# A change to a kernel

A Trainium2 kernel in raw Bass. Each change is traced through the code before it is run; then its result is given, and at the end why.

## The inputs

From the reference program:

~~~python
kernel_name = 'mk_sandwich_d2_jaxref_r8_917bb6'
~~~

The reference program's inputs, by name, type and shape:

~~~text
L0_attn_x: float32 [2, 1024, 256]
L0_attn_wq_codes: float32 [256, 2048]
L0_attn_wq_scales: float32 [8, 2048]
L0_attn_bq: float32 [2048]
L0_attn_wk_codes: float32 [256, 2048]
L0_attn_wk_scales: float32 [8, 2048]
L0_attn_bk: float32 [2048]
L0_attn_wv_codes: float32 [256, 2048]
L0_attn_wv_scales: float32 [8, 2048]
L0_attn_bv: float32 [2048]
L0_attn_wo_codes: float32 [2048, 256]
L0_attn_wo_scales: float32 [64, 256]
L0_attn_bo: float32 [256]
L0_ffn_gate_w: float32 [704, 256]
L0_ffn_up_w: float32 [704, 256]
L0_ffn_down_w: float32 [256, 704]
L0_ffn_gate_s: float32 [704]
L0_ffn_up_s: float32 [704]
L0_ffn_down_s: float32 [256]
L1_attn_w_attn: float32 [256, 768]
L1_attn_b_attn: float32 [768]
L1_attn_w_proj: float32 [256, 256]
L1_attn_b_proj: float32 [256]
L1_ffn_gate_w: float32 [16, 256]
L1_ffn_Wg: float32 [16, 256, 128]
L1_ffn_Wu: float32 [16, 256, 128]
L1_ffn_Wd: float32 [16, 128, 256]
L1_ffn_sWg: float32 [256, 256]
L1_ffn_sWu: float32 [256, 256]
L1_ffn_sWd: float32 [256, 256]
~~~

## The kernel

This version passes the check below. Parts that the changes do not touch are left out, as marked.

~~~python
from contextlib import ExitStack
import concourse.bass as bass
from concourse import mybir
F32 = mybir.dt.float32
F32R = mybir.dt.float32r
BF16 = mybir.dt.bfloat16
ALU = mybir.AluOpType
ACT = mybir.ActivationFunctionType
AX = mybir.AxisListType
P = 128
BATCH, SEQ, C = 2, 1024, 256
TOK = BATCH * SEQ
TT = TOK // P
KC = C // P
NB = 512
GT = NB // P
# ... lines 17 to 28 left out
class Count:
    def __init__(self, sem, base=0):
        self.sem, self.base, self.n = sem, base, 0
    def inc(self, ins):
        ins.then_inc(self.sem, 1)
        self.n += 1
    def wait(self, eng):
        eng.wait_ge(self.sem, self.base + self.n)
# ... lines 37 to 41 left out
class Stage:
    def __init__(self, nc, ctx, name):
        self.nc, self.ctx, self.name = nc, ctx, name
    def sb(self, n, shape, dt=F32):
        return self.ctx.enter_context(self.nc.sbuf_tensor(f"{self.name}_{n}", shape, dt))
    def halves(self, n, shape):
        return [self.sb(f"{n}_{h}", shape, F32R) for h in ("hi", "lo")]
    def sem(self, n):
        return self.ctx.enter_context(self.nc.semaphore(f"{self.name}_{n}"))
# ... lines 51 to 55 left out
def project(nc, out, stationary, moving):
    for kt in range(KC):
        ins = three_passes(nc, out, stationary(kt), moving(kt), start=kt == 0, stop=kt == KC - 1)
# ... lines 59 to 64 left out
def run_block(nc, *programs):
    with nc.Block() as block:
        @block.sync
        def _(sp):
# ... lines 69 to 71 left out
        def _(pool):
# ... lines 73 to 75 left out
        def _(pe):
# ... lines 77 to 79 left out
        def _(act):
# ... lines 81 to 83 left out
        def _(dve):
            for p in programs:
                p.vector(dve)
class Norm:
    groups = TT // GT
    sizes = dict(stats=TT * 6, mean_var=TT * 2, power=GT, veps=TT, neg_mean=TT, rstd=TT, offset=TT)
    def __init__(self, nc, ctx, k, name, *, x=None, load=False, out=None, bank=0, room, ahead=0):
        self.nc, self.k, self.x, self.load, self.out, self.bank = nc, k, x, load or x is None, out, bank
        self.ahead, self.meanwhile = ahead, nothing
        self.done = dict(gpsimd=ahead, scalar=ahead, vector=ahead)
        self.scalings = 0
        self.lag = 0 if x is None else 2
        st = Stage(nc, ctx, name)
# ... lines 97 to 104 left out
        self.loaded = [st.sem(f"loaded{g}") for g in range(self.groups if self.load else 0)]
        self.own, self.power_set, self.pool_own = (st.sem(n) for n in ("own", "power_set", "pool_own"))
        if x is not None:
            self.acc_stats, self.acc_ready, self.acc_normed = (st.sem(n) for n in ("acc_stats", "acc_ready", "acc_normed"))
        if out is None:
            self.x_stats, self.x_ready, self.x_normed = (st.sem(n) for n in ("x_stats", "x_ready", "x_normed"))
            self.turned, self.hi_done, self.lo_done = (st.sem(n) for n in ("turned", "hi_done", "lo_done"))
        else:
            self.x_final, self.stored = st.sem("x_final"), st.sem("stored")
# ... lines 114 to 121 left out
    def sync(self, sp):
        if self.load:
            for g in range(self.ahead, self.groups):
# ... lines 125 to 131 left out
    def last_groups(self):
        return range(max(self.ahead, self.groups - self.lag), self.groups)
# ... lines 134 to 141 left out
    def early_gpsimd(self, pool, g):
        if self.x is not None:
            self.scale_and_offset(pool, g, self.acc_stats, self.acc_ready)
        if g >= self.ahead + self.lag:
# ... lines 146 to 152 left out
    def gpsimd(self, pool):
        if not self.done["gpsimd"]:
            self.prepare(pool)
        for g in range(self.done["gpsimd"], self.groups):
# ... lines 157 to 170 left out
    def normalise(self, src, g, done):
# ... lines 172 to 174 left out
        ins.then_inc(done, 1)
# ... lines 176 to 189 left out
    def early_vector(self, dve, g):
        if self.x is not None:
            self.statistics(dve, self.k.acc, g, self.acc_stats)
        if g >= self.ahead + self.lag:
            self.add_up(dve, g - self.lag)
    def early_scalar(self, act, g):
# ... lines 196 to 198 left out
        if g >= self.ahead + self.lag:
# ... lines 200 to 206 left out
    def take_hi(self, act, g):
        if self.out is None:
            act.wait_ge(self.turned, g + 1)
            self.nc.scalar.activation(self.k.xT[0][:, :, g * NB:(g + 1) * NB], self.banks(g), ACT.Copy).then_inc(self.hi_done, 1)
    def take_lo(self, dve, g):
        if self.out is None:
            dve.wait_ge(self.hi_done, g + 1)
            hi, lo = (h[:, :, g * NB:(g + 1) * NB] for h in self.k.xT)
            self.nc.vector.tensor_tensor(lo, self.banks(g), hi.bitcast(F32), ALU.subtract).then_inc(self.lo_done, 1)
    def turn(self, pe, g):
# ... lines 217 to 219 left out
        for kt in range(KC):
            for j, t in enumerate(self.tiles(g)):
                ins = self.nc.tensor.transpose(self.banks(g)[:, kt, j * P:(j + 1) * P],
                                               self.k.acc[:, t, kt * P:(kt + 1) * P], self.k.ident[:])
        ins.then_inc(self.turned, 1)
    def tensor(self, pe):
        if self.out is None:
            for g in range(self.groups):
                if g and g == self.ahead:
                    self.meanwhile(pe)
                self.turn(pe, g)
    def rest_of_acc(self, dve):
        for g in range(self.done["vector"], self.groups):
            self.early_vector(dve, g)
        self.done["vector"] = self.groups
    def rest(self):
        return Program(nothing, nothing, nothing, self.rest_of_acc, nothing)
    def scalar(self, act):
        for g in range(self.ahead):
            self.take_hi(act, g)
        for g in range(self.done["scalar"], self.groups):
# ... lines 241 to 243 left out
        for g in range(self.ahead, self.groups):
            self.take_hi(act, g)
    def vector(self, dve):
        for g in range(self.ahead):
            self.take_lo(dve, g)
        for g in range(self.done["vector"], self.groups):
# ... lines 250 to 252 left out
        for g in range(self.ahead, self.groups):
            self.take_lo(dve, g)
HP = 2
WQKV = 3 * KC * HP * D0
WO = HP * C
ST = SEQ // P
QG = ST // GT
def attention0_stage(nc, k, name, ins, after):
# ... lines 261 to 263 left out
    qk_uses, v_uses = HP * 2 * SEQ // NB, ST * HP * D0 // NB
    uses = qk_uses + 2 * tiles
    passes = H0 // HP
    scale_rows = FP4_BLOCK
    with ExitStack() as ctx:
        st = Stage(nc, ctx, name)
# ... lines 270 to 276 left out
        bias_o_in, ident_in = st.sem("bias_o_in"), st.sem("ident_in")
# ... lines 278 to 282 left out
        prob = st.sb("prob", [P, 2, SEQ])
        v_whole = scales[:, 0:2 * NB].rearrange("p (a n) -> p a n", a=2)
        norm = Norm(nc, ctx, k, "norm0", room=prob[:, 0, :])
        bias_o = prob[:, 1, 0:C]
        probT = st.halves("probT", [P, 2, ST, NB])
        o = st.halves("o", [P, NB])
# ... lines 289 to 291 left out
        landed, staged_free, w_ready, wo_ready = (st.sem(n) for n in ("landed", "staged_free", "w_ready", "wo_ready"))
        ring_full, ring_hi, ring_free = (st.sem(n) for n in ("ring_full", "ring_hi", "ring_free"))
        scale_set = st.sem("scale_set")
        v_full, v_taken, v_hi_done, v_done = (st.sem(n) for n in ("v_full", "v_taken", "v_hi_done", "v_done"))
        score_full, max_ready, exp_done = (st.sem(n) for n in ("score_full", "max_ready", "exp_done"))
        o_full, o_hi_done, o_done = (st.sem(n) for n in ("o_full", "o_hi_done", "o_done"))
        out_full, out_done, own, split = (st.sem(n) for n in ("out_full", "out_done", "own", "split"))
# ... lines 299 to 306 left out
        def qk_chunk(n):
            return n // (SEQ // NB) % 2, n // (2 * SEQ // NB), n % (SEQ // NB)
        OUT_AT = (2, 4)
        NORM_ACC_DVE, NORM_ACC_ACT, NORM_X_DVE, NORM_X_ACT = (2, 4), (9, 10), (11, 12), (13, 14)
        def halves(eng, projections, attend, begin_norm=None):
            projections(0, 0, first=True)
            with eng.Fori(0, passes - 1) as m:
# ... lines 314 to 316 left out
            attend(passes - 1, 0)
            projections(passes - 1, 1)
            attend(passes - 1, 1, begin_norm)
        @block.sync
        def _(sp):
# ... lines 322 to 345 left out
            with sp.Fori(0, passes) as m:
                sp.wait_ge(staged_free, m + 1)
                load(m)
            sp.wait_ge(staged_free, passes + 1)
            for g in range(after.ahead):
# ... lines 351 to 353 left out
        def _(pool):
            pool.nop().then_inc(staged_free, 1)
# ... lines 356 to 359 left out
            for _ in range(2):
                pool.nop().then_inc(v_done, 1)
# ... lines 362 to 394 left out
            with pool.Fori(0, passes - 1) as m:
# ... lines 396 to 398 left out
                pool.nop().then_inc(staged_free, 1)
                split_weights(m + 1)
            pool.wait_ge(wo_ready, passes)
            pool.nop().then_inc(staged_free, 1)
            v_lo(passes - 1)
            after.prepare(pool)
            for g in range(after.ahead):
                after.early_gpsimd(pool, g)
            for g in range(after.ahead):
                after.scale_x(pool, g)
            after.early_gpsimd(pool, after.ahead)
            after.done["gpsimd"] = after.ahead + 1
        @block.tensor
        def _(pe):
# ... lines 413 to 415 left out
            def project_qk(half, b, some):
                for n in some:
                    which, head, c = qk_chunk(n)
                    cols = slice(head * D0, (head + 1) * D0)
                    tokens = slice(b * SEQ + c * NB, b * SEQ + (c + 1) * NB)
# ... lines 421 to 424 left out
                    project(nc, qk_bank(n), lambda kt: [h[:, which, kt, cols] for h in w],
                            lambda kt: [h[:, kt, tokens] for h in k.xT]).then_inc(ring_full, 1)
            def project_v(half, b, n):
# ... lines 428 to 431 left out
                for j in range(2):
                    t = b * ST + 2 * n + j
                    mm = project(nc, v_bank(n)[:, j * HP * D0:(j + 1) * HP * D0],
                                 lambda kt: [h[:, kt, t * P:(t + 1) * P] for h in k.xT],
                                 lambda kt: [h[:, 2, kt, :] for h in w])
                mm.then_inc(v_full, 1)
            def score(half, i):
                head, t = i // ST, i % ST
                pe.wait_ge(exp_done, half * tiles + i + 1)
                for c in range(SEQ // NB):
                    mm = three_passes(nc, scores(i)[:, c, :], [h[:, head, t * P:(t + 1) * P] for h in q],
                                      [h[:, head, c * NB:(c + 1) * NB] for h in key])
                mm.then_inc(score_full, 1)
            def turn(half, i):
                pe.wait_ge(exp_done, half * tiles + i + 3)
                for half_tile in range(2):
                    use = turn_use(i, half_tile)
                    take_ring(half, use)
                    for j in range(GT):
                        kt = half_tile * GT + j
                        mm = nc.tensor.transpose(ring(use)[:, j * P:(j + 1) * P], prob[:, i % 2, kt * P:(kt + 1) * P], k.ident[:])
                    mm.then_inc(ring_full, 1)
            def weighted_v(half, g, part):
                head = g // QG
                if part == 0:
                    pe.wait_ge(ring_free, half * uses + turn_use((g + 1) * GT - 1, 1) + 3)
                    if g == groups - 1:
                        pe.wait_ge(exp_done, half * tiles + tiles - 1 + 2)
# ... lines 460 to 464 left out
                for kt in range(part * n, (part + 1) * n):
                    mm = three_passes(nc, o_bank(g), [h[:, kt, head * D0:(head + 1) * D0] for h in v],
                                      [h[:, g % 2, kt, :] for h in probT], start=kt == 0, stop=kt == ST - 1)
                if part == GT - 1:
                    mm.then_inc(o_full, 1)
            def output(half, g, part):
# ... lines 471 to 474 left out
                for j in range(2):
                    t = part * 2 + j
                    mm = three_passes(nc, out_bank[:, j * C:(j + 1) * C], [h[:, t * P:(t + 1) * P] for h in o],
                                      [h[:, g // QG, :] for h in wo])
                mm.then_inc(out_full, 1)
# ... lines 480 to 520 left out
            for part in range(2):
                output(passes * BATCH - 1, groups - 1, part)
        @block.scalar
        def _(act):
            for _ in range(2):
                act.nop().then_inc(exp_done, 1)
            norm.scalar(act)
            def exp(half, i):
# ... lines 529 to 531 left out
                nc.scalar.activation(prob[:, i % 2, :], scores(i).rearrange("p a b -> p (a b)"), ACT.Exp,
                                     bias=neg_max[:, i % 2:i % 2 + 1],
                                     accum_out=total[:, i:i + 1]).then_inc(exp_done, 1)
            def projections(m, b, first=False):
                half = m * BATCH + b
                for n in range(qk_uses):
                    which, head, c = qk_chunk(n)
                    act.wait_ge(ring_full, half * uses + n + 1)
                    nc.scalar.activation((q, key)[which][0][:, head, c * NB:(c + 1) * NB], qk_bank(n), ACT.Identity,
# ... lines 541 to 543 left out
            def attend(m, b, beside=None):
                half = m * BATCH + b
                for i in range(tiles):
                    g, j = i // GT, i % GT
                    for half_tile in range(2):
                        use = turn_use(i, half_tile)
                        act.wait_ge(ring_full, half * uses + use + 1)
                        nc.scalar.activation(
                            probT[0][:, g % 2, half_tile * GT:(half_tile + 1) * GT, j * P:(j + 1) * P],
# ... lines 553 to 567 left out
            def begin_norm(i):
                if i in NORM_ACC_ACT:
                    after.early_scalar(act, NORM_ACC_ACT.index(i))
                if i in NORM_X_ACT:
                    after.normalise_x(act, NORM_X_ACT.index(i))
            halves(act, projections, attend, begin_norm)
            after.early_scalar(act, after.ahead)
            after.done["scalar"] = after.ahead + 1
        @block.vector
        def _(dve):
            for _ in range(2):
                dve.nop().then_inc(ring_free, 1)
            dve.nop().then_inc(o_done, 1)
            dve.nop().then_inc(out_done, 1)
# ... lines 582 to 605 left out
            def projections(m, b, first=False):
                half = m * BATCH + b
                for n in range(qk_uses):
                    if not first and n in OUT_AT:
                        add_up(half - 1, (b - 1) % BATCH, groups - 1, OUT_AT.index(n))
# ... lines 611 to 614 left out
                    to = [h[:, head, c * NB:(c + 1) * NB] for h in (q, key)[which]]
# ... lines 616 to 618 left out
            def attend(m, b, beside=None):
                half = m * BATCH + b
                for i in range(tiles):
# ... lines 622 to 624 left out
                    for half_tile in range(2):
                        use = turn_use(i, half_tile)
                        dve.wait_ge(ring_hi, half * uses + use + 1)
                        to = [h[:, g % 2, half_tile * GT:(half_tile + 1) * GT, j * P:(j + 1) * P] for h in probT]
# ... lines 629 to 646 left out
            def begin_norm(i):
                if i in NORM_ACC_DVE:
                    dve.wait_ge(out_done, (passes * BATCH - 1) * groups * 2 + 1)
                    after.early_vector(dve, NORM_ACC_DVE.index(i))
                if i in NORM_X_DVE:
                    after.add_up(dve, NORM_X_DVE.index(i))
            halves(dve, projections, attend, begin_norm)
            dve.wait_ge(out_done, passes * BATCH * groups * 2 - 1)
            after.early_vector(dve, after.ahead)
            after.done["vector"] = after.ahead + 1
            for part in range(2):
                add_up(passes * BATCH - 1, BATCH - 1, groups - 1, part)
def mlp_stage(nc, ctx, k, name, w_dram, n_chunks, before, after, *, hidden_scales=None, out_scale=None, weigh=None,
# ... lines 660 to 662 left out
    per_chunk = TOK // NB
    pair = 2 * per_chunk
    last = n_chunks // 2 - 1
    st = Stage(nc, ctx, name)
    staged = st.sb("staged", [P, 2, cols])
    w_hi, w_lo = st.halves("w", [P, 2, cols])
    gate_act = st.sb("gate_act", [P, 2, NB])
    hidden = st.sb("hidden", [P, 2, NB])
    hid_hi, hid_lo = st.halves("hid", [P, 2, NB])
    landed = [st.sem(f"landed{n}") for n in range(2)]
    staged_free, hi_split, w_ready = (st.sem(n) for n in ("staged_free", "hi_split", "w_ready"))
    gate_full, up_full, silu_done, prod_done = (st.sem(n) for n in ("gate_full", "up_full", "silu_done", "prod_done"))
    hi_done, lo_done, down_full, acc_done = (st.sem(n) for n in ("hi_done", "lo_done", "down_full", "acc_done"))
    if hidden_scales is not None:
        scales = st.sb("scales", [P, 2, n_chunks])
        gate_scale = st.sb("gate_scale", [P, 2])
        scales_in, scale_set = st.sem("scales_in"), st.sem("scale_set")
    if out_scale is not None:
        row = st.sb("row", [P, C])
        row_in, scaled = st.sem("row_in"), st.sem("scaled")
# ... lines 683 to 697 left out
    def gate_up(pe, m, s):
        e, c = s // per_chunk % 2, s % per_chunk
        step = m * pair + s
        tokens = slice(c * NB, (c + 1) * NB)
        if c == 0:
            pe.wait_ge(w_ready, m * 2 + s // per_chunk + 1)
        x = lambda kt: [h[:, kt, tokens] for h in k.xT]
        pe.wait_ge(before.lo_done, c + 1)
        pe.wait_ge(silu_done, step + 1)
        project(nc, gate_bank(s), lambda kt: [w[:, e, kt * IM:(kt + 1) * IM] for w in (w_hi, w_lo)],
                x).then_inc(gate_full, 1)
        pe.wait_ge(prod_done, step + 1)
        project(nc, up_bank(s), lambda kt: [w[:, e, cols_up + kt * IM:cols_up + (kt + 1) * IM]
# ... lines 711 to 741 left out
    def first_banks(act):
        for _ in range(2):
            act.nop().then_inc(silu_done, 1)
    def scalar(act):
# ... lines 746 to 767 left out
        after.done["scalar"] = per_chunk - 1
    def gpsimd(pool):
        for _ in range(2):
            pool.nop().then_inc(lo_done, 1)
# ... lines 772 to 783 left out
        after.done["gpsimd"] = per_chunk - 1
    def split_weights(dve, m, e):
# ... lines 786 to 795 left out
        dve.nop().then_inc(staged_free, 1)
    def first_weights(dve):
        for _ in range(2):
            dve.nop().then_inc(prod_done, 1)
        for _ in range(4):
            dve.nop().then_inc(acc_done, 1)
# ... lines 802 to 804 left out
    def vector(dve):
# ... lines 806 to 853 left out
        after.done["vector"] = per_chunk
    if early_steps:
        before.meanwhile = first_steps
    return Program(first_loads, nothing, first_banks, first_weights, nothing), Program(sync, tensor, scalar, vector, gpsimd)
def route_stage(nc, ctx, k, name, router_dram, weigh, before):
    st = Stage(nc, ctx, name)
# ... lines 860 to 866 left out
    landed, own, r_ready, logits_full, score_ready = (
        st.sem(n) for n in ("landed", "own", "r_ready", "logits_full", "score_ready"))
    def sync(sp):
        sp.dma_start(router[:], router_dram).then_inc(landed, 16)
    def logits(pe, tiles):
        for t in tiles:
            if t % GT == 0:
                pe.wait_ge(before.lo_done, t // GT + 1)
            ins = project(nc, k.psum[:, 0, t * N_EXPERT:(t + 1) * N_EXPERT],
                          lambda kt: [h[:, kt, t * P:(t + 1) * P] for h in k.xT],
                          lambda kt: [r[:, kt, :] for r in (r_hi, r_lo)])
        return ins
    ahead = before.ahead * GT
    def first_logits(pe):
        pe.wait_ge(r_ready, 1)
        logits(pe, range(ahead))
    before.meanwhile = first_logits
    def tensor(pe):
        logits(pe, range(ahead, TT)).then_inc(logits_full, 1)
# ... lines 886 to 910 left out
        link.step(dve, nc.vector.tensor_scalar(rest[:], rest[:], 0.0, None, ALU.is_lt))
        link.step(dve, nc.vector.tensor_tensor(rest[:], rest[:], score[:], ALU.mult))
        link.step(dve, nc.vector.tensor_tensor(weigh[:, N_SHARED * TT:].rearrange("p (e t) -> p t e", t=TT), rest[:],
                                               factor[:].unsqueeze(2).broadcast_to([P, TT, N_EXPERT]), ALU.mult))
    return (Program(sync, nothing, nothing, vector, nothing), Program(nothing, tensor, scalar, nothing, nothing),
            (find_best, take_best, sum_best, weigh_best))
HG = 4
HEAD_ROWS = P // HG
STACK = 64
N_SHIFT = 2 * GT
def attention1_stage(nc, k, name, ins, before, after):
    passes = H1 // HG
    chunks = SEQ // NB
    pairs = HG // 2
    half_steps = [(c, kt, h) for c in range(chunks) for kt in range((c + 1) * GT) for h in range(HG)]
    half_pieces = [(c, t, part, 2 * pair + i) for c in range(chunks) for pair in range(pairs)
                   for t in range(c * GT, (c + 1) * GT) for part in range(c + 1) for i in range(2)]
    assert len(half_steps) == len(half_pieces)
    HALF = len(half_steps)
    PASS = BATCH * HALF
    STEPS, HALVES = passes * PASS, passes * BATCH
    LEAD_SCORES, LEAD_MAX, FIRST = 3, 40, 16
    chunk_start = [half_steps.index((c, 0, 0)) for c in range(chunks)] + [HALF]
    stack_jobs = [(c, pair, which) for c in range(chunks) for pair in range(pairs) for which in range(2)]
    N_STACK = len(stack_jobs)
    PROJ_STEPS, STACK_STEPS = (0, 16), (3, 4, 7, 9, 20, 22, 35, 38)
    PROLOGUE_USES = chunks + N_STACK
    V_USES = TT * C // NB
    V_STEPS = range(2 - LEAD_MAX, 2 - LEAD_MAX + 4 * V_USES, 4)
    SCORE_BANKS, PROBS = 3, 6
    def misc_jobs(g):
        half, r = g // HALF, g % HALF
        jobs = []
        for c in range(chunks):
            of = (g + LEAD_MAX - 2) // HALF
            if (g + LEAD_MAX - 2) % HALF == chunk_start[c + 1] % HALF:
                of -= int(c == chunks - 1)
                if 0 <= of < HALVES:
                    jobs.append(("maxima", of, c))
        if g in V_STEPS:
            jobs.append(("v", 0, V_STEPS.index(g)))
        if g >= 0 and r in PROJ_STEPS and half + 1 < HALVES:
            jobs.append(("project", half + 1, PROJ_STEPS.index(r)))
# ... lines 954 to 960 stand in the diff
    first_use, uses = {}, PROLOGUE_USES
    for g in range(-LEAD_MAX, STEPS + FIRST):
        first_use[g] = uses
        uses += len(misc_jobs(g))
# ... lines 965 to 974 stand in the diff
        with eng.Fori(0, passes - 1) as m:
            for g in range(FIRST, FIRST + PASS):
                step(m, g)
        for g in range(STEPS - PASS + FIRST, STEPS + FIRST):
            step(0, g)
    with ExitStack() as ctx:
        st = Stage(nc, ctx, name)
        w_in = st.sb("w_in", [P, KC * P])
        w = st.halves("w", [P, KC, P])
        wv = st.halves("wv", [P, KC, C])
        wp = st.halves("wp", [P, passes, C])
        bias_in, bias = st.sb("bias_in", [P, 1]), st.sb("bias", [P, 1])
        to_stack = st.sb("to_stack", [P, 2 * 2 * pairs, P], F32R)
        one = st.sb("one", [P, 1])
        masks = st.sb("masks", [P, 2, P], BF16)
        ident_b = st.sb("ident_b", [P, P], BF16)
        tile_rows = st.sb("tile_rows", [P, GT, P])
        sum_rows = st.sb("sum_rows", [P, HG])
        q = [[st.sb(f"q_{b}{h}", [P, SEQ], F32R) for h in range(HG)] for b in range(BATCH)]
        key = [[st.sb(f"key_{b}{h}", [P, SEQ], F32R) for h in range(HG)] for b in range(BATCH)]
        qk = st.halves("qk", [P, chunks, NB])
        v_all = st.sb("v_all", [P, TT, C])
        v = [st.sb(f"v_{b}", [P, ST, HG, 2 * D1]) for b in range(BATCH)]
        peaks = st.sb("peaks", [P, 2, HALF])
        peak = st.sb("peak", [P, HG, GT])
        shift = st.sb("shift", [P, HG, STACK + N_SHIFT])
        probT = st.sb("probT", [P, PROBS, NB])
        o = st.sb("o", [P, chunks, NB])
        over_sum = st.sb("over_sum", [P, GT * HG])
        wide = st.sb("wide", [P, GT * HG, HEAD_ROWS])
        factor = wide[:].rearrange("p a b -> p (a b)")
        y = st.halves("y", [P, NB])
        wv_in, early = factor, probT[:].rearrange("p a b -> p (a b)")
        wp_in = early[:, 0:passes * C]
        bias_v = early[:, passes * C:(passes + 1) * C]
        bias_y = early[:, (passes + 2) * C:(passes + 3) * C]
        masks_in = early[:, (passes + 1) * C:(passes + 2) * C].rearrange("p (a b) -> p a b", b=P)
        to_stack_in = early[:, (passes + 3) * C:(passes + 3) * C + 4 * pairs * P]
        consts, landed, w_free, w_ready, split = (
            st.sem(n) for n in ("consts", "landed", "w_free", "w_ready", "split"))
        to_stack_ready = st.sem("to_stack_ready")
        prepared, zeroed, ones_set, wv_ready, wp_ready = (st.sem(n) for n in ("prepared", "zeroed", "ones_set", "wv_ready", "wp_ready"))
        max_full, max_free, peak_done, shift_ready, shifted = (
# ... lines 1018 to 1024 stand in the diff
        max_bank = lambda n: k.psum[:, n % 2, :]
        score_bank = lambda g: k.psum[:, 2 + g % SCORE_BANKS, :]
        o_bank = k.psum[:, 5, :]
        misc_bank = lambda n: k.psum[:, 6 + n % 2, :]
        stack_rows = lambda h: slice(h % 2 * STACK, (h % 2 + 1) * STACK)
        shift_rows = lambda h: slice(0, N_SHIFT) if h % 2 else slice(STACK, STACK + N_SHIFT)
        other_rows = lambda h: slice(0, STACK) if h % 2 else slice(STACK, P)
        shift_cols = lambda h: slice(STACK, STACK + N_SHIFT) if h % 2 else slice(0, STACK + N_SHIFT)
        chunk = lambda c: slice(c * NB, (c + 1) * NB)
        def wait_misc(eng, m, use):
            eng.wait_ge(misc_free[use % 2], m * (USES // 2) + use // 2 + 1)
        def wait_read(eng, m, use):
            eng.wait_ge(misc_free[use % 2], m * (USES // 2) + use // 2 + 2)
        @block.sync
        def _(sp):
            before.sync(sp)
            for to, n in ((to_stack_in, "to_stack"), (wv_in, "w_v"), (masks_in, "masks"),
                          (tile_rows[:], "tile_rows"), (sum_rows[:], "sum_rows"), (wp_in, "w_proj")):
# ... lines 1043 to 1045 left out
            with sp.Fori(0, passes) as m:
# ... lines 1047 to 1050 left out
        def _(pool):
            for _ in range(chunks):
                pool.nop().then_inc(y_ready, 1)
            pool.nop().then_inc(w_free, 1)
# ... lines 1055 to 1057 left out
            def halve(whole, parts, ready, n):
                width = whole.shape[1]
                nc.gpsimd.tensor_tensor(parts[0], whole, one[:].broadcast_to([P, width]), ALU.mult).then_inc(split, 1)
                pool.wait_ge(split, n)
                nc.gpsimd.tensor_tensor(parts[1], whole, f32(parts[0]), ALU.subtract).then_inc(ready, 1)
            def split_weights(m, at):
                pool.wait_ge(landed, (m + at + 1) * 32)
                if at:
                    pool.wait_ge(qk_lo, (m + at) * BATCH * chunks)
                nc.gpsimd.tensor_tensor(bias[:], bias_in[:], one[:], ALU.mult)
                halve(w_in[:], [flat(h[:]) for h in w], w_ready, m + at + (3 if at else 1))
                pool.wait_ge(w_ready, m + at + 1)
                pool.nop().then_inc(w_free, 1)
            def out_operand(m, half, c, use):
                at = m * BATCH * chunks * 2 + (chunks * half + c) * 2
                wait_read(pool, m, use)
                nc.gpsimd.tensor_tensor(factor, o[:, c, :], factor, ALU.mult).then_inc(y_split, 1)
                pool.wait_ge(y_split, at + 1)
                nc.gpsimd.tensor_tensor(y[0][:], factor, one[:].broadcast_to([P, NB]), ALU.mult).then_inc(y_split, 1)
# ... lines 1077 to 1082 stand in the diff
                    pool.wait_ge(weighed, m * PASS + (half - 1) * HALF + SCORE_BANKS)
                nc.gpsimd.tensor_tensor(
                    v[b][:, :, :, 0:D1],
                    v_all[:, b * ST:(b + 1) * ST, bass.ds((m + half // BATCH) * HG * D1, HG * D1)].rearrange("p t (h d) -> p t h d", d=D1),
                    one[:].unsqueeze(2).unsqueeze(3).broadcast_to([P, ST, HG, D1]), ALU.mult).then_inc(v_ready, 1)
# ... lines 1088 to 1096 stand in the diff
                        pool.wait_ge(inverted, m * BATCH * chunks + half * chunks + c + 1)
                        nc.gpsimd.tensor_tensor(wide[:], over_sum[:].unsqueeze(2).broadcast_to([P, GT * HG, HEAD_ROWS]),
                                                one[:].unsqueeze(2).broadcast_to([P, GT * HG, HEAD_ROWS]), ALU.mult).then_inc(widened, 1)
                        pool.wait_ge(widened, m * BATCH * chunks + half * chunks + c + 1)
                    if kind == "spread":
                        out_operand(m, half, c, first_use[g] + n)
                if g in NORM_ACC_POOL:
                    after.early_gpsimd(pool, NORM_ACC_POOL.index(g))
                if g in NORM_X_POOL:
                    after.scale_x(pool, NORM_X_POOL.index(g))
            before.gpsimd(pool)
            split_weights(0, 0)
            pool.wait_ge(consts, 128)
            halve(wv_in, [flat(h[:]) for h in wv], wv_ready, 2)
            halve(wp_in, [flat(h[:]) for h in wp], wp_ready, 3)
            pool.wait_ge(wp_ready, 1)
            pads = [(key[0][h], rows(h), value) for h in range(HG) for rows, value in ((other_rows, 0.0), (shift_rows, 1.0))]
            for h in range(HG):
                pads += [(q[1][h], other_rows(h), 0.0), (key[1][h], other_rows(h), 0.0), (key[1][h], shift_rows(h), 1.0)]
# ... lines 1116 to 1124 left out
        def _(pe):
            def maxima_scores(m, n):
                half, (c, t, part, h) = n // HALF, half_pieces[n % HALF]
                b = half % BATCH
                rows = stack_rows(h)
                keys = slice(part * NB, min((part + 1) * NB, (t + 1) * P))
                bank = max_bank(n)[:, 0:keys.stop - keys.start]
                if part == 0 and t % GT == 0 and h % 2 == 0:
                    pe.wait_ge(stacked, m * BATCH * N_STACK * 2 + (half * N_STACK + stack_jobs.index((c, h // 2, 1)) + 1) * 2)
                pe.wait_ge(max_free, m * PASS + n + 1)
                own = keys.stop == (t + 1) * P
                mm = nc.tensor.matmul(bank, q[b][h][rows, t * P:(t + 1) * P], key[b][h][rows, keys], start=True, stop=not own)
                if own:
                    mm = nc.tensor.matmul(bank[:, -P:], ident_b[:], masks[:, 0, :], start=False, stop=True)
                mm.then_inc(max_full, 1)
            def scores(m, g):
                half, (c, kt, h) = g // HALF, half_steps[g % HALF]
                b = half % BATCH
                q0 = max(0, kt - c * GT) * P
                if g == 0:
                    pe.wait_ge(ones_set, 1 + 2 * HG)
                if kt == 0:
# ... lines 1147 to 1155 stand in the diff
                q0 = max(0, kt - c * GT) * P
# ... lines 1157 to 1163 stand in the diff
                                     stop=kt == (c + 1) * GT - 1).then_inc(weighed, 1)
            def project_qk(m, half, c, bank):
                pe.wait_ge(w_ready, m + half // BATCH + 1)
                tokens = slice(half % BATCH * SEQ + c * NB, half % BATCH * SEQ + (c + 1) * NB)
                return project(nc, bank, lambda kt: [x[:, kt, :] for x in w], lambda kt: [x[:, kt, tokens] for x in k.xT])
            def stack(m, half, j, bank):
                c, pair, which = stack_jobs[j]
                pe.wait_ge(qk_lo, m * BATCH * chunks + half * chunks + c + 1)
                for part in range(2):
                    mm = nc.tensor.matmul(bank, to_stack[:, (which * pairs + pair) * 2 + part, :], qk[part][:, c, :],
                                          start=part == 0, stop=part == 1)
                return mm
            def shared(m, g):
                for n, (kind, half, c) in enumerate(misc_jobs(g)):
                    use = first_use[g] + n
                    misc = misc_bank(use)
                    wait_misc(pe, m, use)
                    at = half * chunks + c
                    if kind == "project":
                        mm = project_qk(m, half, c, misc)
                    elif kind == "stack":
                        mm = stack(m, half, c, misc)
                    elif kind == "v":
                        pe.wait_ge(wv_ready, 1)
                        for j in range(2):
                            t = 2 * c + j
                            mm = project(nc, misc[:, j * C:(j + 1) * C], lambda kt: [x[:, kt, t * P:(t + 1) * P] for x in k.xT],
                                         lambda kt: [x[:, kt, :] for x in wv])
                    elif kind == "maxima":
                        pe.wait_ge(shift_ready, m * BATCH * chunks + at + 1)
                        for h in range(HG):
                            cols = shift_cols(h)
                            mm = nc.tensor.transpose(misc[0:cols.stop - cols.start, h * P:(h + 1) * P], shift[:, h, cols], k.ident[:])
                    elif kind == "sums":
                        pe.wait_ge(o_done, m * BATCH * chunks + at + 2)
                        for t in range(GT):
                            mm = nc.tensor.matmul(misc[:, t * HG:(t + 1) * HG], o[:, c, t * P:(t + 1) * P], sum_rows[:],
                                                  start=True, stop=True)
                    elif kind == "spread":
                        pe.wait_ge(widened, m * BATCH * chunks + at + 1)
                        for t in range(GT):
                            mm = nc.tensor.matmul(
# ... lines 1206 to 1208 left out
                    else:
                        pe.wait_ge(y_ready, m * BATCH * chunks + at + 1 + chunks)
                        for j in range(2):
                            t = 2 * int(kind == "out1") + j
                            mm = three_passes(nc, misc[:, j * C:(j + 1) * C], [x[:, t * P:(t + 1) * P] for x in y],
                                              [x[:, bass.ds(m + half // BATCH, 1), :].squeeze(1) for x in wp])
                    mm.then_inc(misc_full, 1)
            def step(m, g):
                if 0 <= g + LEAD_SCORES < STEPS:
                    scores(m, g + LEAD_SCORES)
                if g + LEAD_MAX < STEPS:
                    maxima_scores(m, g + LEAD_MAX)
                shared(m, g)
                if 0 <= g < STEPS and g % HG == HG - 1:
# ... lines 1223 to 1226 left out
            for use in range(PROLOGUE_USES):
                wait_misc(pe, 0, use)
                if use < chunks:
                    project_qk(0, 0, use, misc_bank(use)).then_inc(misc_full, 1)
                else:
                    stack(0, 0, use - chunks, misc_bank(use)).then_inc(misc_full, 1)
# ... lines 1233 to 1236 left out
        def _(act):
            for _ in range(SCORE_BANKS):
                act.nop().then_inc(exp_done, 1)
            act.nop().then_inc(o_done, 1)
# ... lines 1241 to 1243 left out
            def take_stack(m, half, j, use):
# ... lines 1245 to 1251 left out
                act.nop().then_inc(misc_free[use % 2], 1)
            def exp(m, g):
                c, kt, _ = half_steps[g % HALF]
                q0 = max(0, kt - c * GT) * P
                act.wait_ge(weighed, m * PASS + g + 1)
                act.wait_ge(scores_full, m * PASS + g + 1)
                nc.scalar.activation(probT[:, g % PROBS, q0:], score_bank(g)[:, q0:], ACT.Exp,
                                     scale=float(D1) ** -0.5).then_inc(exp_done, 1)
            def copy_o(m, half, c):
                act.wait_ge(y_ready, m * BATCH * chunks + half * chunks + c + 1)
                act.wait_ge(weighed, m * PASS + half * HALF + chunk_start[c + 1] + PROBS)
                nc.scalar.activation(o[:, c, :], o_bank, ACT.Copy).then_inc(o_done, 1)
            def step(m, g):
                half, r = g // HALF, g % HALF
                if 0 <= g + LEAD_SCORES < STEPS:
                    exp(m, g + LEAD_SCORES)
                if 0 <= g < STEPS and r == chunk_start[1]:
# ... lines 1269 to 1271 left out
                for n, (kind, of, j) in enumerate(misc_jobs(g)):
                    use = first_use[g] + n
# ... lines 1274 to 1277 left out
                    if kind == "spread":
                        act.wait_ge(misc_full, m * USES + use + 1)
                        nc.scalar.activation(factor, misc_bank(use), ACT.Copy).then_inc(misc_free[use % 2], 1)
                if g in NORM_ACC_ACT:
                    after.early_scalar(act, NORM_ACC_ACT.index(g))
                if g in NORM_X_ACT:
                    after.normalise_x(act, NORM_X_ACT.index(g))
            for _ in range(PROBS):
                act.nop().then_inc(weighed, 1)
            before.scalar(act)
            for h in range(HG):
                rows = other_rows(h)
                zeros = q[0][h][rows].rearrange("p (t n) -> p t n", n=P)
                done = nc.scalar.activation(zeros, k.ident[rows].unsqueeze(1).broadcast_to(list(zeros.shape)), ACT.Copy,
                                            scale=0.0)
            done.then_inc(zeroed, 1)
            act.wait_ge(w_ready, 1)
            for use in range(PROLOGUE_USES):
                if use < chunks:
                    take_projection(0, 0, use, use)
                else:
                    take_stack(0, 0, use - chunks, use)
            timeline(act, step)
        @block.vector
        def _(dve):
            for _ in range(2):
                dve.nop().then_inc(max_free, 1)
            for n in range(2):
                dve.nop().then_inc(misc_free[n], 1)
            def take_max(m, n):
                half, (c, t, part, h) = n // HALF, half_pieces[n % HALF]
                width = min(NB, (t + 1) * P - part * NB)
                dve.wait_ge(max_full, m * PASS + n + 1)
                nc.vector.tensor_reduce(peaks[:, half % 2, n % HALF:n % HALF + 1], max_bank(n)[:, 0:width], AX.X, ALU.max,
                                        negate=True).then_inc(max_free, 1)
                if n % HALF + 1 in chunk_start:
                    take_shift(m, half, c, n)
            def take_shift(m, half, c, n):
# ... lines 1316 to 1319 left out
                dve.wait_ge(max_free, m * PASS + n + 3)
                if c == 0:
                    nc.vector.tensor_copy(by_head(peak[:]), of_chunk[:, :, :, :, 0]).then_inc(peak_done, 1)
                else:
                    for pair in range(pairs):
                        done = nc.vector.tensor_tensor(peak[:, 2 * pair:2 * pair + 2, :], of_chunk[:, pair, :, :, 0],
                                                       of_chunk[:, pair, :, :, 1], ALU.min)
                    done.then_inc(peak_done, 1)
                base = m * BATCH * chunks * 2 + (half * chunks + c) * 2
                dve.wait_ge(peak_done, base + 1)
                nc.vector.tensor_copy(hi.bitcast(F32R), peak[:]).then_inc(peak_done, 1)
                dve.wait_ge(peak_done, base + 2)
                nc.vector.tensor_tensor(lo, peak[:], hi, ALU.subtract).then_inc(shift_ready, 1)
            def take_lo(m, half, c, use):
                n = m * BATCH * chunks + half * chunks + c + 1
# ... lines 1335 to 1338 left out
                dve.nop().then_inc(misc_free[use % 2], 1)
            def place_maxima(m, g, h):
                for n, (kind, half, c) in enumerate(misc_jobs(g)):
                    if kind == "maxima":
                        use, rows = first_use[g] + n, shift_rows(h)
# ... lines 1344 to 1348 left out
                        if h == HG - 1:
                            dve.wait_ge(shifted, m * BATCH * chunks * HG + (half * chunks + c + 1) * HG)
                            dve.nop().then_inc(misc_free[use % 2], 1)
            def shared(m, g):
                for h in range(HG):
                    if g - h >= -LEAD_MAX:
                        place_maxima(m, g - h, h)
                for n, (kind, half, c) in enumerate(misc_jobs(g)):
                    use = first_use[g] + n
                    misc = misc_bank(use)
                    if kind in ("spread", "stack"):
# ... lines 1360 to 1362 left out
                        continue
                    if kind == "maxima":
                        continue
                    dve.wait_ge(misc_full, m * USES + use + 1)
                    b, at = half % BATCH, half * chunks + c
                    if kind == "v":
                        nc.vector.tensor_tensor(
                            v_all[:, 2 * c:2 * c + 2, :], misc.rearrange("p (t n) -> p t n", t=2),
                            bias_v.unsqueeze(1).broadcast_to([P, 2, C]), ALU.add).then_inc(misc_free[use % 2], 1)
                    elif kind == "sums":
                        nc.vector.reciprocal(over_sum[:], misc[:, 0:GT * HG]).then_inc(inverted, 1)
                        dve.wait_ge(inverted, m * BATCH * chunks + at + 1)
                        dve.nop().then_inc(misc_free[use % 2], 1)
                    else:
                        t = b * ST + c * GT + 2 * int(kind == "out1")
                        nc.vector.tensor_tensor(k.acc[:, t:t + 2, :], k.acc[:, t:t + 2, :],
                                                misc.rearrange("p (t n) -> p t n", n=C), ALU.add).then_inc(misc_free[use % 2], 1)
            def step(m, g):
                if g + LEAD_MAX < STEPS:
# ... lines 1382 to 1388 stand in the diff
            before.rest_of_acc(dve)
            before.vector(dve)
            dve.wait_ge(consts, 128)
            nc.vector.tensor_copy(to_stack[:].rearrange("p a b -> p (a b)"), to_stack_in).then_inc(to_stack_ready, 1)
            nc.vector.tensor_copy(masks[:], masks_in)
            nc.vector.tensor_copy(ident_b[:], k.ident[:]).then_inc(prepared, 1)
            nc.vector.memset(shift[:], 0.0)
            dve.wait_ge(zeroed, 1)
            for c in range(chunks):
                take_lo(0, 0, c, c)
            nc.vector.tensor_copy(k.acc[:], bias_y.unsqueeze(1).broadcast_to([P, TT, C]))
            for b in range(BATCH):
                nc.vector.memset(v[b][:, :, :, D1:], 1.0)
            timeline(dve, step)
def build(nc, ins, out):
    with ExitStack() as ctx:
        k = Core()
        def sb(n, s, d=F32):
            return ctx.enter_context(nc.sbuf_tensor(n, s, d))
# ... lines 1408 to 1411 left out
        k.psum = ctx.enter_context(nc.psum_tensor("psum", [P, 8, NB], F32))
        k.x = sb("x_sb", [P, TT, C])
        half = TT // GT // BATCH
        room = sb("room_sb", [P, sum(Norm.sizes.values())])[:]
        norm1 = Norm(nc, ctx, k, "norm1", x=k.x, room=room, load=True, bank=4, ahead=half)
        norm2 = Norm(nc, ctx, k, "norm2", x=k.x, room=room)
        norm3 = Norm(nc, ctx, k, "norm3", x=k.x, room=room, bank=4, ahead=half)
# ... lines 1419 to 1431 left out
def kernel(**inputs):
# ... lines 1433 to 1438 left out
    def chunks(gate, up, down):
# ... lines 1440 to 1449 left out
    arrays["ffn0_w"] = chunks(*(pad_hidden(given[f"L0_ffn_{n}_w"]).T for n in ("gate", "up")),
# ... lines 1451 to 1454 left out
    passes = H1 // HG
    qk = w_attn[:, :2 * C].reshape(KC, P, 2, passes, HG * D1)
    arrays["w_attn"] = qk.transpose(3, 1, 0, 2, 4).reshape(passes, P, KC * P)
    arrays["b_qk"] = b_attn[:2 * C].reshape(2, passes, HG * D1).transpose(1, 0, 2).reshape(passes, P, 1)
# ... lines 1459 to 1466 left out
    arrays["moe_w"] = np.concatenate([
        chunks(given["L1_ffn_sWg"], given["L1_ffn_sWu"], given["L1_ffn_sWd"]),
        chunks(side_by_side(given["L1_ffn_Wg"]), side_by_side(given["L1_ffn_Wu"]),
# ... lines 1470 to 1472 left out
    arrays["masks"] = np.stack([np.triu(later, 1), np.tril(later, -1)], axis=1)
    arrays["to_stack"] = np.zeros((P, 2, HG // 2, 2, P), np.float32)
    for which, parts in enumerate(((0, 1, 0), (0, 0, 1))):
# ... lines 1476 to 1492 left out
~~~

## The check

Each version is built for the chip and then run in the instruction-level simulator with its race detector on. The run must end, and the outputs must be finite and agree with the reference within bounds. A version can fail by a data race, a semaphore race, a deadlock, NaN or inf, wrong values, a read of memory that it has not written, or a refusal by the build. The simulator fills memory that was never written with NaN and refuses most reads of bytes that still belong to an earlier tile.

## Change 1, to the kernel above

~~~diff
--- before.py
+++ after.py
@@ -954,7 +954,7 @@
         if g >= 0 and r in STACK_STEPS and half + 1 < HALVES:
             jobs.append(("stack", half + 1, STACK_STEPS.index(r)))
         for at, kind, back, c in ((18, "sums", 0, 0), (23, "spread", 0, 0), (31, "out0", 0, 0), (33, "out1", 0, 0),
-                                  (2, "sums", 1, 1), (5, "spread", 1, 1), (14, "out0", 1, 1), (15, "out1", 1, 1)):
+                                  (11, "sums", 1, 1), (15, "spread", 1, 1), (21, "out0", 1, 1), (22, "out1", 1, 1)):
             if r == at and 0 <= half - back < HALVES:
                 jobs.append((kind, half - back, c))
         return jobs
@@ -965,10 +965,11 @@
     v_use = [first_use[g] + misc_jobs(g).index(("v", 0, n)) for n, g in enumerate(V_STEPS)]
     USES = first_use[FIRST + PASS] - first_use[FIRST]
     assert USES % 2 == 0
+    OUT1 = 22
     LAST = STEPS - HALF
-    NORM_ACC_DVE, NORM_X_DVE = (LAST + 17, LAST + 19), (LAST + 27, LAST + 29)
-    NORM_ACC_POOL, NORM_X_POOL = (LAST + 19, LAST + 21), (LAST + 29, LAST + 31)
-    NORM_ACC_ACT, NORM_X_ACT = (LAST + 21, LAST + 24), (LAST + 49, LAST + 51)
+    NORM_ACC_DVE, NORM_X_DVE = (LAST + 24, LAST + 26), (LAST + 34, LAST + 36)
+    NORM_ACC_POOL, NORM_X_POOL = (LAST + 26, LAST + 28), (LAST + 36, LAST + 38)
+    NORM_ACC_ACT, NORM_X_ACT = (LAST + 28, LAST + 31), (LAST + 49, LAST + 51)
     def timeline(eng, step):
         for g in range(-LEAD_MAX, FIRST):
             step(0, g)
@@ -1018,7 +1019,8 @@
             st.sem(n) for n in ("max_full", "max_free", "peak_done", "shift_ready", "shifted"))
         misc_full, qk_hi, qk_lo, stacked = (st.sem(n) for n in ("misc_full", "qk_hi", "qk_lo", "stacked"))
         misc_free = [st.sem(f"misc_free{n}") for n in range(2)]
-        scores_full, exp_done, weighed = (st.sem(n) for n in ("scores_full", "exp_done", "weighed"))
+        scores_full, exp_done, cleared, weighed = (
+            st.sem(n) for n in ("scores_full", "exp_done", "cleared", "weighed"))
         v_ready, inverted, widened = (st.sem(n) for n in ("v_ready", "inverted", "widened"))
         o_done, y_split, y_ready = (st.sem(n) for n in ("o_done", "y_split", "y_ready"))
         block = ctx.enter_context(nc.Block())
@@ -1077,6 +1079,17 @@
                 pool.wait_ge(y_split, at + 2)
                 nc.gpsimd.tensor_tensor(y[1][:], factor, f32(y[0][:]), ALU.subtract).then_inc(y_ready, 1)
                 pool.wait_ge(y_ready, m * BATCH * chunks + chunks * half + c + 1 + chunks)
+            def clear(m, g):
+                c, kt, _ = half_steps[g % HALF]
+                if kt < c * GT:
+                    pool.nop().then_inc(cleared, 1)
+                else:
+                    q0 = (kt - c * GT) * P
+                    prob = probT[:, g % PROBS, q0:q0 + P]
+                    pool.wait_ge(exp_done, m * PASS + g + 1 + SCORE_BANKS)
+                    pool.nop()
+                    nc.gpsimd.affine_select(out=prob, in_=prob, pattern=[[1, P]], compare_op=ALU.is_ge, fill=0.0, base=0,
+                                            channel_multiplier=-1).then_inc(cleared, 1)
             def take_v(m, half):
                 b = half % BATCH
                 if half > 1:
@@ -1088,9 +1101,11 @@
                 pool.wait_ge(v_ready, m * BATCH + half + 1)
             def step(m, g):
                 half, r = g // HALF, g % HALF
-                if g >= 0 and r == 8 and half + 1 < HALVES:
+                if 0 <= g + LEAD_SCORES < STEPS:
+                    clear(m, g + LEAD_SCORES)
+                if g >= 0 and r == 20 and half + 1 < HALVES:
                     take_v(m, half + 1)
-                if g >= 0 and half % BATCH == 0 and r == 30 and half // BATCH + 1 < passes:
+                if g >= 0 and half % BATCH == 0 and r == 27 and half // BATCH + 1 < passes:
                     split_weights(m, half // BATCH + 1)
                 for n, (kind, half, c) in enumerate(misc_jobs(g)):
                     if kind == "sums":
@@ -1147,9 +1162,7 @@
                     pe.wait_ge(shifted, m * BATCH * chunks * HG + (half * chunks + c) * HG + h + 1)
                 pe.wait_ge(exp_done, m * PASS + g + 1)
                 mm = nc.tensor.matmul(score_bank(g)[:, q0:], key[b][h][:, kt * P:(kt + 1) * P],
-                                      q[b][h][:, c * NB + q0:(c + 1) * NB], start=True, stop=kt < c * GT)
-                if kt >= c * GT:
-                    mm = nc.tensor.matmul(score_bank(g)[:, q0:q0 + P], ident_b[:], masks[:, 1, :], start=False, stop=True)
+                                      q[b][h][:, c * NB + q0:(c + 1) * NB], start=True, stop=True)
                 mm.then_inc(scores_full, 1)
             def weigh_v(m, g):
                 half, (c, kt, _) = g // HALF, half_steps[g % HALF]
@@ -1157,7 +1170,8 @@
                 if kt == 0:
                     pe.wait_ge(o_done, m * BATCH * chunks + half * chunks + c + 1)
                     pe.wait_ge(v_ready, m * BATCH + half + 1)
-                pe.wait_ge(exp_done, m * PASS + g + 1 + SCORE_BANKS)
+                done, ahead = (cleared, 0) if kt >= c * GT else (exp_done, SCORE_BANKS)
+                pe.wait_ge(done, m * PASS + g + 1 + ahead)
                 for h in range(HG):
                     nc.tensor.matmul(o_bank[h * HEAD_ROWS:(h + 1) * HEAD_ROWS, q0:], v[half % BATCH][:, kt, h, :],
                                      probT[:, (g - HG + 1 + h) % PROBS, q0:], start=kt == 0,
@@ -1382,7 +1396,7 @@
                     take_max(m, g + LEAD_MAX)
                 shared(m, g)
                 if g in NORM_ACC_DVE:
-                    wait_read(dve, m, first_use[LAST + 15] + misc_jobs(LAST + 15).index(("out1", HALVES - 2, chunks - 1)))
+                    wait_read(dve, m, first_use[LAST + OUT1] + misc_jobs(LAST + OUT1).index(("out1", HALVES - 2, chunks - 1)))
                     after.early_vector(dve, NORM_ACC_DVE.index(g))
                 if g in NORM_X_DVE:
                     after.add_up(dve, NORM_X_DVE.index(g))
~~~

### Trace

1. The hunks, in order:
   - `misc_jobs`: the four `back=1` jobs move from residues 2, 5, 14, 15 to 11, 15, 21, 22. This touches `misc_bank`, `misc_full`, `misc_free`, `first_use` and `USES`.
   - `OUT1 = 22` is new, and the DVE and Pool norm steps and `NORM_ACC_ACT` shift.
   - A semaphore `cleared` is created.
   - Pool gains `clear`, an `affine_select` on a 128-column block of `probT`, or a nop.
   - Pool `step` calls `clear`; `take_v` moves to residue 20 and `split_weights` to 27.
   - `scores` loses the mask matmul into PSUM banks 2..4.
   - `weigh_v` waits on `cleared` for diagonal tiles, else on `exp_done`.
   - The DVE norm wait names step `LAST + OUT1`.

2. Sizes. `chunks` is 2, `half_steps` has 16 + 32 entries, so `HALF` = 48 and `PASS` = 96. `o_bank[h * HEAD_ROWS:(h + 1) * HEAD_ROWS]` has 32 rows and its stationary is `2 * D1` wide, so D1 = 16. `v_all` has 256 columns taken `HG * D1` = 64 per pass, so `passes` = 4. Then `STEPS` = 384, `HALVES` = 8, `LAST` = 336, and `FIRST` stays 16.

3. Mask values. Partition p is a key and column j a query. `base=0`, `channel_multiplier=-1`, `pattern=[[1, P]]` give j - p, and `is_ge` keeps j >= p. Columns from `q0` are exactly the diagonal tile, since `c * NB + q0 = kt * P`. Unmasked scores go through Exp, but the select replaces them with 0.0. The operand is fp32 in SBUF, which Pool may touch. The values are right.

4. Slots. Does the select run before Exp, or after the slot is reused? `pool.wait_ge(exp_done, m * PASS + g + 1 + SCORE_BANKS)` covers the three opening nops and exp g. Exp of g + 6 waits for `weighed` at g + 7, six nops plus weigh g, and weigh g follows `cleared`. Slot g % 6 is safe if `cleared` is a true count.

5. Is it a true count? `clear(15)` issues a select and `clear(16)` issues `pool.nop().then_inc(cleared, 1)` with no wait between them. Residue 12 has no Pool job. The Trainium skill's PSUM page says that a nop is executed by the sequencer, which waits only for dispatch of earlier instructions. So 15 selects plus the nop of 16 could meet the PE wait for 16 while select 15 is in flight. This is a possible semaphore race, depending on how the nop is modelled. It stays open.

6. `take_v` at residue 20. The visible wait is `weighed` at `(half - 1) * HALF + 3`, which by itself leaves three matmuls of the last group. The Pool steps `sums` at 11 and `spread` at 15 come earlier; `inverted` follows `o_done`, which follows `copy_o`'s full `weighed` wait. The old v has been read by then. `split_weights` at 27 waits for `qk_lo` at 4 per pass, reached by the project at residue 16. Both close.

7. Shared buffers. `wide` is rewritten at 18 after `out_operand` of 15 ended with its `y_ready` wait. `y` is rewritten at 23 after `wait_read` on the spread use, whose matmuls follow out1 of 22 on PE. `over_sum` at 18 follows PE's spread, which waited for `widened`. The maxima bank taken at residue 10 is released at 13, before spread takes that bank at 15. No fault in these.

8. Next the rolled loop. `timeline` runs g = -40..15 unrolled, then `Fori(0, passes - 1)`, three trips, over g = 16..111, then g = 304..399 with m = 0. The jobs of a trip come from `misc_jobs(g)` at g = 16..111. Is that list the same for every trip? The guard is `0 <= half - back < HALVES`. The old `back=1` residues were all below 16, so the window held them at g = 50, 53, 62, 63 and 98, 101, 110, 111, all with half >= 1.

9. Now residues 21 and 22 fall at g = 21 and 22 with half = 0, so `half - back` = -1 and out0 and out1 are absent. That suits m = 0. For m = 1 the same body stands for g = 117 and 118, where half 1, chunk 1 should be projected out; for m = 2 it is half 3. Those outputs are never added to `k.acc`. The window does hold g = 69, 70 for half 0.

10. Use counts. A full half has 2 project, 8 stack, 8 table and 2 maxima jobs, 20 in all, or 40 a pass. The window 16..111 misses two, so `USES` = 38. It is even, so `assert USES % 2 == 0` passes. The three trips use 3 * 38 = 114 numbers.

11. `first_use` is built by walking every g to `STEPS + FIRST`. From 16 to 304 it adds 38 + 40 + 40 = 118, because g = 117, 118, 213, 214 do list the jobs. The final section begins at `first_use[16]` + 118, while only `first_use[16]` + 114 jobs have run. In the passing code both figures were 120.

12. At g = 304, residue 16, the job is project. PE runs `wait_misc`, that is `misc_free[use % 2]` >= `use // 2 + 1`, with `use` four too large. Each bank's semaphore gets one increment per use plus one opening nop, so the target is two above anything the preceding jobs can supply. ACT likewise waits for `misc_full` at `use + 1`, four beyond. Only PE's blocked job could raise it. The wait is never met.

13. Does something stop the run sooner? In trips m = 1, 2 the offsets `m * USES` agree with the 38 jobs actually issued, and `y_ready`, `widened` and `o_done` counts do not depend on out0 or out1. The trips finish, with wrong sums. The DVE wait at `LAST + OUT1` finds its tuple, as half 7 minus 1 is `HALVES - 2`, but it lies beyond the hang.

14. Weighing. The mismatch of 118 against 114 holds on every schedule and blocks PE at g = 304. The lost outputs would give wrong values, but the run does not end. The nop count of step 5 could be reported earlier as a semaphore race, yet it depends on the nop overtaking a select. The forecast is a hang in the last section.

Verdict before the run: it deadlocks (chance of passing: 4 in 100).

### Result

The version failed with a semaphore race.

~~~text
SemaphoreRace: PE (I-7857) waits for semaphore $226 attn1_cleared >= 16, which can be met by Pool (I-6659) (incremented it to 13), Pool (I-6662) (incremented it to 14), Pool (I-6665) (incremented it to 15), Pool (I-6668) (incremented it to 16) and also by Pool (I-6669) (incremented it to 17), Pool (I-6670) (incremented it to 18), Pool (I-6671) (incremented it to 19), Pool (I-6676) (incremented it to 20), Pool (I-6677) (incremented it to 21), Pool (I-6678) (incremented it to 22): on hardware the wait may pass after either.
~~~

## Trying a fix

Step 5 found it: selects 12 to 15 raise `attn1_cleared` to 13 to 16, while unwaited nops of `clear(16)` to `clear(21)` make 17 to 22. Each nop must follow earlier counts. Steps 8 to 12 give a second fault: `FIRST` must exceed residue 22.

~~~diff
--- before.py
+++ after.py
@@ -930,5 +930,5 @@
     PASS = BATCH * HALF
     STEPS, HALVES = passes * PASS, passes * BATCH
-    LEAD_SCORES, LEAD_MAX, FIRST = 3, 40, 16
+    LEAD_SCORES, LEAD_MAX, FIRST = 3, 40, 24
     chunk_start = [half_steps.index((c, 0, 0)) for c in range(chunks)] + [HALF]
     stack_jobs = [(c, pair, which) for c in range(chunks) for pair in range(pairs) for which in range(2)]
@@ -1083,4 +1083,5 @@
                 c, kt, _ = half_steps[g % HALF]
                 if kt < c * GT:
+                    pool.wait_ge(cleared, m * PASS + g)
                     pool.nop().then_inc(cleared, 1)
                 else:
~~~

Before nop g the count must be `m * PASS + g`, so its increment follows every one that the PE wait counted. With `FIRST` at 24 the window 24..119 holds 40 jobs in every trip, `USES` is 40, and the tail to 407 includes out0 and out1 of half 7 at 405 and 406. `take_v(0, 1)` moves to the prologue. The risk is a left-out line tied to the old boundary at 16, or a buffer hazard that the race hid. Chance of passing: 81 in 100.

The patched version passed the check.

The run bears out that the wait before the nop closes the reported race, and that the program with `FIRST` at 24 ends with right values; the patched version was not run on a chip. It was not run with either hunk alone, so neither is proven singly. The patch cures the fault and keeps the whole change. It gives up Pool's running ahead of unfinished selects at a nop; the waits before nops that follow another nop add little.

## Why change 1 failed

The deciding rule is the Trainium skill's PSUM page: a nop runs on the sequencer, which waits only for dispatch of earlier engine instructions. Where every increment is 1, as here, an increment that a wait did not count is safe only if ordered after that wait or after the increments counted. Before the change `weigh_v` waited on `exp_done` for every tile, and the mask was added on PE ahead of Exp.

The second fault has its own rule: the body of `Fori` is built once, so a job with `back` at 1 must have its residue below `FIRST`. Otherwise the body takes the first occurrence of that residue from half 0, where the guard drops the job, and it is missing there in every trip.

By the first rule a chip would be harmed too: PE could read a diagonal block of `probT` before its entries with j < p are zeroed (not run).

The trace in hindsight. Step 5 reached the exact pair but left it open "depending on how the nop is modelled", and step 14 ranked it below the hang. The rule it had cited settles the matter, and the check lists a semaphore race as a failure. The kernel's own lines also show the needed form: `pool.wait_ge(w_ready, m + at + 1)` stands before `pool.nop().then_inc(w_free, 1)`. The race sits near g = 15, the hang only at g = 304, so it is also met first.

Steps 8 to 12 recount correctly: 38 jobs in the window 16..111, 118 numbers against 114 issued. That second fault appears in no message (not run alone). In the patched version the window 24..119 holds g = 69, 70, 117 and 118, so both figures become 120. The trace did not follow the end of the timeline: with `FIRST` at 16 it stops at g = 399, before out0 and out1 of half 7 at 405 and 406, which the patched version reaches.

To carry over. Where a change makes a nop and an engine instruction increment the same semaphore, check that a nop's increment that the other engine's wait does not count is ordered after the increments that the wait counts, or after that wait itself. A wait for the earlier increments before a nop that follows an engine instruction gives the first of these. Also rank a race at the first steps above a hang in the last section.
